# A change to a kernel

A Trainium2 kernel in raw Bass for eight cores. Each change is traced through the code before it is run; then its result is given, and at the end why.

## The inputs

From the reference program:

~~~python
kernel_name = 'mk_conv_preact_d2_conv_nchw96_61ad1a'
~~~

The reference program's inputs, by name, type and shape, before any split over the cores:

~~~text
x: float32 [2, 96, 96, 96]
L0_conv_W_in: float32 [96, 384]
L0_conv_b_in: float32 [384]
L0_conv_w_dw: float32 [192, 1, 3, 3]
L0_conv_b_dw: float32 [192]
L0_conv_A_log: float32 [768, 16]
L0_conv_Dp: float32 [768]
L0_conv_W_x: float32 [768, 38]
L0_conv_W_delta: float32 [6, 768]
L0_conv_b_delta: float32 [768]
L0_conv_ln_g: float32 [192]
L0_conv_ln_b: float32 [192]
L0_conv_W_out: float32 [192, 96]
L1_conv_xw: float32 [256, 96]
L1_conv_xb: float32 [256]
L1_conv_bcw: float32 [512, 96]
L1_conv_bcb: float32 [512]
L1_conv_dw: float32 [256, 96]
L1_conv_db: float32 [256]
L1_conv_yw: float32 [256, 256]
L1_conv_yb: float32 [256]
L1_conv_mw: float32 [256, 1024]
L1_conv_mb: float32 [256]
L1_conv_gw: float32 [256, 1024]
L1_conv_gb: float32 [256]
L1_conv_ow: float32 [96, 256]
L1_conv_ob: float32 [96]
~~~

## The kernel

This version passes the check below. Parts that the changes do not touch are left out, as marked.

~~~python
from contextlib import ExitStack
import concourse.bass as bass
from concourse import mybir
F32, F32R = mybir.dt.float32, mybir.dt.float32r
ALU = mybir.AluOpType
ACT = mybir.ActivationFunctionType
C, H, W = 96, 96, 96
L = H * W
D = 192
N = 16
EPS = 1e-5
BATCHES, CORES = 2, 8
QUARTERS = CORES // BATCHES
R4 = 4 * W
NR = L // R4
HH = H // 2
# ... lines 17 to 21 left out
T = 512
TB = T // 128
NCH = L // T
# ... lines 25 to 36 left out
STEPS = range(-N - LEAD - 1, (NCH + 1) * N)
ADD, TURN, STATS, RSTD, SHIFT, NORM, BACK, SCALE, GATE, OUT, RESIDUAL = 0, 0, 1, 1, 2, 2, 2, 3, 3, 4, 4
LATE = 0
LAST_LAG = RESIDUAL
IN_RING, N_RING, G_RING, LATE_RING = 4, 2, 3, 4
D_STEPS = (5, 7)
SC_RING = 8
H_RING, DBU_RING = 3, 3
LAT = 256
NPASS = LAT // 128
NDIR = 4
DIRS = (0, 2, 1, 3)
SW = 2 * R4
NS = L // SW
HRING, CRING = 6, 2
# ... lines 52 to 61 stand in the diff
def vmamba_then_s6(nc, x, win, wdw, wdv, v192, wxp, alog, dp, wdel, wout, w1, b1, yw, yb, wt, bm, ow, ob, const, inner,
                   pick, out):
    ctx = ExitStack()
    with ctx:
        def sb(name, shape):
            return ctx.enter_context(nc.sbuf_tensor(name, shape, F32))
        def sem(name):
            return ctx.enter_context(nc.semaphore(name))
        u_d = nc.dram_tensor("u_d", [D, L], F32).ap()
        bc_d = nc.dram_tensor("bc_d", [2, N, T], F32).ap()
        z_d = nc.dram_tensor("z_d", [D, L], F32).ap()
        yf_d = nc.dram_tensor("yf_d", [D, L], F32).ap()
        yb_d = nc.dram_tensor("yb_d", [D, L], F32).ap()
        h_d = [nc.dram_tensor(f"h{ct}_d", [NDIR, 128, L], F32).ap() for ct in range(NPASS)]
        x1_d = nc.dram_tensor("x1_d", [2, C, L], F32).ap()
        mf_d = nc.dram_tensor("mf_d", [128, 8 * 2 * LAT], F32).ap()
# ... lines 78 to 84 left out
        picked = ctx.enter_context(nc.sbuf_tensor("picked", [128, 2 * NDIR * PIECES], mybir.dt.uint32))
# ... lines 86 to 94 left out
        dsum = sb("dsum", [128, 2])
        carry = sb("carry", [128, N, KT])
        cct = sb("cct", [128, 3, TB, N])
        wo = sb("wo", [128, 2, C])
        bnst = sb("bnst", [C, NCH * 6])
        mv = sb("mv", [C, 2])
        gn = sb("gn", [C, 8])
        b1t = sb("b1t", [128, 8])
        b1s = sb("b1s", [128, 8])
        nb1 = sb("nb1", [128, 2])
        zero = sb("zero", [128, 1])
        ybt = sb("ybt", [128, 2])
        bmt = sb("bmt", [128, 4])
        bmf = sb("bmf", [128, 4])
        owt = sb("owt", [128, 2, C])
# ... lines 110 to 115 stand in the diff
        rs = sb("rs", [128, 2, TB])
        nm = sb("nm", [128, 2, TB])
        bsum = sb("bsum", [128, NDIR, 4])
        arena = sb("arena", [128, ARENA])
        arena_at = nc.sbuf_base - 4 * ARENA
        def lay(at, sizes):
            out_ = []
            for n in sizes:
                out_.append(arena[:, at:at + n])
                at += n
            assert at <= ARENA, at
            return out_
        def part_at(name, at, shape):
            return nc.alloc_sbuf_tensor_at(name, shape, F32R, offset=arena_at + 4 * at).ap()
        (xr,) = lay(0, [L])
        xr = xr[0:C, :]
        p_xp, p_wa, p_wi, p_x2, p_ac, p_us, p_z = lay(L, [PW * PW, 9 * 128, D, 2 * (HH + 2) * PW, 2 * HH * W, 2 * R4, 4 * T])
# ... lines 133 to 143 left out
        x_rows_hi = [part_at(f"x_rows_hi_{q}", at_rows + q * step, [C + 1, 6, PW]) for q in range(2)]
        x_rows_lo = [part_at(f"x_rows_lo_{q}", at_rows + (2 + q) * step, [C + 1, 6, PW]) for q in range(2)]
        taps_hi, taps_lo = (part_at(f"taps_{i}", at_taps + i * 9 * 128, [C + 1, 9, 128]) for i in range(2))
        assert at_taps + 2 * 9 * 128 <= ARENA
        (dt, du, dbu, h, bb, ab, uu, ee, ww, ll, xd, ys, sc, f_wt, f_out) = lay(0, [
            2 * KT * T, 2 * KT * T, DBU_RING * KT * T, H_RING * KT * T, 4 * T, 2 * T, 2 * 4 * T,
            2 * T, 2 * T, 2 * T, T, PAIRS * T, SC_RING * UC, 2 * 2 * LAT, 2 * LAT])
# ... lines 151 to 156 left out
        uu = uu.rearrange("p (q j t) -> p q j t", q=2, j=4)
        ys = ys.rearrange("p (k t) -> p k t", k=PAIRS)
        f_wt = f_wt.rearrange("p (k m) -> p k m", k=2)
        (o_n, o_g, o_z) = lay(L, [N_RING * TB * D, G_RING * 2 * T, LATE_RING * 2 * T])
        (o_in,) = lay(27648, [IN_RING * 4 * T])
        o_in = o_in.rearrange("p (q i j t) -> p q i j t", q=IN_RING, i=2, j=2)
        o_n = o_n.rearrange("p (q b c) -> p q b c", q=N_RING, b=TB)
        o_g, o_z = (v.rearrange("p (q j t) -> p q j t", q=q, j=2) for v, q in ((o_g, G_RING), (o_z, LATE_RING)))
        second, l_0 = lay(0, [2 * L, 2 * L])
        l_av = [v.rearrange("p (i l) -> p i l", i=2) for v in (l_0, second)]
        l_a, l_v = (l_av[0][:, 0, :], l_av[1][:, 1, :]), (l_av[0][:, 1, :], l_av[1][:, 0, :])
        l_w, l_sg, l_t, l_h, l_cp, l_x = lay(4 * L, [8 * 128, 2 * R4, 2 * R4, HRING * SW, CRING * 2 * SW, 2 * R4])
        l_sg, l_t, l_x = (v.rearrange("p (q t) -> p q t", q=2) for v in (l_sg, l_t, l_x))
        l_h = l_h.rearrange("p (q t) -> p q t", q=HRING)
        l_cp = l_cp.rearrange("p (q i t) -> p q i t", q=CRING, i=2)
# ... lines 172 to 195 stand in the diff
        ZP = (bank[4:6], bank[6:8])
        TAP_GROUPS, TAP_BANKS = ((0, 4), (4, 8), (8, 9)), (bank[0], bank[1], bank[5])
        phase_done = sem("phase_done")
        weights_in = sem("weights_in")
        yw_in = sem("yw_in")
        merge_part_in = sem("merge_part_in")
        merge_bias_copied = sem("merge_bias_copied")
        norm_weights_in = sem("norm_weights_in")
        image_in = [sem(f"image_in_{i}") for i in range(IMAGE_PIECES)]
        merge_weight_psum = sem("merge_weight_psum")
        merge_weight_copied = sem("merge_weight_copied")
        merge_bias_psum = sem("merge_bias_psum")
        merge_bias = sem("merge_bias")
        merge_weight_stored = sem("merge_weight_stored")
        stats_mean = sem("stats_mean")
# ... lines 211 to 285 left out
        l1_zero = sem("l1_zero")
        l1_psum = sem("l1_psum")
        l1_gate = sem("l1_gate")
        l1_bgate = sem("l1_bgate")
        l1_v = sem("l1_v")
        l1_scanned = sem("l1_scanned")
        l1_columns_copied = sem("l1_columns_copied")
        l1_stored = [sem(f"l1_stored_{q}") for q in range(HRING)]
        x1_stored = sem("x1_stored")
        x1_columns_copied = sem("x1_columns_copied")
        x1_columns_stored = [sem(f"x1_columns_stored_{q}") for q in range(2)]
        merge_weights_in = sem("merge_weights_in")
        weight_high = sem("weight_high")
        weight_split = sem("weight_split")
        c_weight_high = sem("c_weight_high")
# ... lines 301 to 308 stand in the diff
        y_split = sem("y_split")
        merge_psum = sem("merge_psum")
        merge_gate = sem("merge_gate")
        merge_prod = sem("merge_prod")
        merge_out_psum = sem("merge_out_psum")
        merge_out = sem("merge_out")
        out_stored = sem("out_stored")
        def barrier(eng, index):
            eng.drain().then_inc(phase_done, 1)
            eng.wait_ge(phase_done, ENGINES * (index + 1))
        def wait(eng, semaphore, count):
            if count > 0:
                eng.wait_ge(semaphore, count)
        def is_state(g):
            return 0 <= g < NCH * N
# ... lines 324 to 340 left out
        def columns(v, i, width, back=False):
            at = bass.ds(W - width - i * width if back else i * width, width)
            if len(v.shape) == 3:
# ... lines 344 to 346 left out
        scans = [(0, 0, s) for s in range(NS)]
        for s in range(NS):
            scans += [others[3 * s + 0], others[3 * s + 1], (1, 0, s), others[3 * s + 2]]
        scans += [(1, d, s) for s in range(NS) for d in range(1, NDIR)]
        turn_of = {scan: n for n, scan in enumerate(scans)}
        first_half = turn_of[0, NDIR - 1, NS - 1] + 1
        copies = [scan for scan in scans if scan[1] >= 2]
        copy_of = {scan: n for n, scan in enumerate(copies)}
        parts = [(ct, k) for ct in range(NPASS) for k in range(NDIR)]
        halves = ((0, 128), (1, 64))
        post = [*range(1, NCH - 1), 0, NCH - 1]
        def folded(c):
            return divmod(c - 1, NPASS + 1) if 1 <= c <= NDIR * (NPASS + 1) else None
# ... lines 360 to 367 left out
        block = ctx.enter_context(nc.Block())
        @block.sync
        def _(sp):
            for i, arrived in enumerate(image_in):
                at = bass.ds(i * L // IMAGE_PIECES, L // IMAGE_PIECES)
                sp.dma_start(xr[:, at], x[0, :, at]).then_inc(arrived, 16)
            sp.wait_ge(pads_zeroed, 1)
            sp.dma_start(p_xp[C:C + 1, :, :], inner.rearrange("o (h w) -> o h w", w=PW)).then_inc(edge_in, 16)
            loads = [
                (dps[:, :, :], dp), (wdl[:, :], wdel), (wo[0:128, 0, :], wout[0:128, :]), (wo[0:64, 1, :], wout[128:D, :]),
                (b1t[:, :], b1), (bmt[:, :], bm), (owt[:, :, :], ow.rearrange("(k p) c -> p k c", p=128)),
                (obt[:, :], ob), (ybt[:, :], yb), (picked[:, :], pick),
# ... lines 380 to 385 left out
            assert len(loads) == LOADS
            for to, of in loads:
                sp.dma_start(to, of).then_inc(weights_in, 16)
            def store_z(c):
                at = bass.ds(c * T, T)
# ... lines 391 to 393 left out
            def store_set(set_):
# ... lines 395 to 400 left out
                else:
                    for half in range(2):
                        sp.wait_ge(sets_silu, 3 + half)
                        rows = slice(half * HH // 2, (half + 1) * HH // 2)
                        sp.dma_start(u_d[0:128, (HH + half * HH // 2) * W:(HH + (half + 1) * HH // 2) * W],
                                     p_ac[:, 1, rows, :].rearrange("p h w -> p (h w)")).then_inc(sets_stored, 16)
            for c in range(Z_EARLY):
                store_z(c)
            for r2 in range(NR // 4):
                for q in range(2):
# ... lines 411 to 414 left out
                    sp.dma_start(u_d[0:128, bass.ds(r * R4, R4)], p_us[:, q, :]).then_inc(u_stored[q], 16)
# ... lines 416 to 423 left out
            def load_u(m):
# ... lines 425 to 427 left out
                u, fwd, bwd = uu[:, m % 2], bass.ds(m * T, T), bass.ds(L - T - m * T, T)
                for to, of in ((u[:, 0, :], u_d[0:128, fwd]), (u[0:64, 1, :], u_d[128:D, fwd]),
                               (u[:, 2, :], u_d[0:128, bwd]), (u[64:128, 3, :], u_d[128:D, bwd])):
                    sp.dma_start(to, of).then_inc(u_in[m % 2], 16)
# ... lines 432 to 434 left out
            def store_y(c):
                at = bass.ds(c * T, T)
# ... lines 437 to 447 left out
            def load_merge_part(d):
                part = wt[d * LAT:(d + 1) * LAT, :].rearrange("(k p) m -> p k m", p=128)
                wait(sp, merge_bias_copied, d)
                sp.dma_start(f_wt, part).then_inc(merge_part_in, 16)
            def store_merge_part(d, ct):
                sp.wait_ge(merge_weight_copied, NPASS * d + ct + 1)
                sp.dma_start(mf_d[:, (2 * d + ct) * 2 * LAT:(2 * d + ct + 1) * 2 * LAT], f_out).then_inc(merge_weight_stored, 16)
# ... lines 455 to 458 left out
            for c in range(NCH):
                for p in range(N // 2):
# ... lines 461 to 463 left out
                    if p == 2 and folded(c - 1) and folded(c - 1)[1] < NPASS:
# ... lines 465 to 471 left out
            def load_sums(c):
                at, q = bass.ds(post[c] * T, T), in_slot(c)
# ... lines 474 to 476 left out
                back = bass.ds(L - T - post[c] * T, T)
                for i, (of, where) in enumerate(((yf_d, at), (yb_d, back))):
                    sp.dma_start(o_in[:, q, i, 0, :], of[0:128, where]).then_inc(post_in[q], 16)
                    sp.dma_start(o_in[0:64, q, i, 1, :], of[128:D, where]).then_inc(post_in[q], 16)
# ... lines 481 to 490 left out
            def load_late(c):
                at, late = bass.ds(post[c] * T, T), c % LATE_RING
                wait(sp, post_gated, 2 * (c - LATE_RING + 1))
                sp.dma_start(o_z[:, late, 0, :], z_d[0:128, at]).then_inc(post_z_in[late], 16)
                sp.dma_start(o_z[0:64, late, 1, :], z_d[128:D, at]).then_inc(post_z_in[late], 16)
                sp.dma_start(xr[:, at], x[0, :, at]).then_inc(post_z_in[late], 16)
            turns([(ADD, load_later_sums), (LATE, load_late)])
            sp.dma_start(l_w, w1).then_inc(l1_weights_in, 16)
            barrier(sp, 2)
            sp.dma_start(x1_d[0], xr).then_inc(x1_stored, 16)
            for n, (ct, d, s) in enumerate(scans):
                for r in range(2 * n, 2 * n + 2) if n < NS else ():
                    sp.wait_ge(x1_columns_copied, r + 1)
                    sp.dma_start(x1_d[1, :, r * R4:(r + 1) * R4], l_x[:, r % 2, :]).then_inc(x1_columns_stored[r % 2], 16)
                sp.wait_ge(l1_scanned, n + 1)
                if n + 1 == first_half:
                    sp.wait_ge(merge_weight_stored, 16 * NPASS * NDIR)
                    sp.dma_start(m_w.rearrange("p k m -> p (k m)"), mf_d).then_inc(merge_weights_in, 16)
                sp.dma_start(h_d[ct][DIRS[d], :, s * SW:(s + 1) * SW], l_h[:, n % HRING, :]).then_inc(l1_stored[n % HRING], 16)
            for q in range(HRING):
                sp.wait_ge(l1_stored[q], len(scans) // HRING * 16)
# ... lines 512 to 518 stand in the diff
        def _(pool):
            pool.memset(one_row[:, :], 1.0).then_inc(row_set, 1)
            pool.memset(p_xp, 0.0).then_inc(pads_zeroed, 1)
            pool.wait_ge(taps_high, 1)
            pool.tensor_tensor(taps_lo, p_wa, taps_hi.bitcast(F32), ALU.subtract).then_inc(taps_split, 1)
            for r in range(NR // 2):
                pool.wait_ge(rows_high, r + 1)
                wait(pool, conv_psum, r - 1)
                pool.tensor_tensor(x_rows_lo[r % 2], conv_rows(r), x_rows_hi[r % 2].bitcast(F32), ALU.subtract) \
                    .then_inc(rows_split, 1)
            barrier(pool, 0)
            def times_u(m, pair):
                ks = slice(2 * pair, 2 * pair + 2)
                pool.wait_ge(dt_ready, KT * m + 2 * pair + 2)
                wait(pool, dBu_ready, 2 * N * (m - 1))
                pool.tensor_tensor(du[:, m % 2, ks, :], dt[:, m % 2, ks, :], u_of(m, pair), ALU.mult).then_inc(du_ready, 2)
            def keep_carry(g):
                n, slot = g % N, (g - 1) % H_RING
                last = h[:, slot:slot + 2, :, T - 1] if slot + 1 < H_RING else h[:, ::-2, :, T - 1]
                pool.wait_ge(scanned, KT * (g + 1))
                pool.tensor_copy(carry[:, n - 1:n + 1, :], last).then_inc(carry_kept, 2)
            def state(g):
# ... lines 541 to 545 left out
                for half in range(2):
# ... lines 547 to 549 left out
                    pool.tensor_tensor(dbu[:, g % DBU_RING, ks, :], du[:, c % 2, ks, :], b, ALU.mult).then_inc(dBu_ready, 1)
            for step in STEPS:
                if is_state(step - 1) and step % 2 == 0:
                    keep_carry(step - 1)
                if is_state(step + 1):
                    state(step + 1)
                if (made := piece(step, DU_AT)) and made[1] % 2:
                    times_u(made[0], made[1] // 2)
            barrier(pool, 1)
            def gate(c):
                pool.wait_ge(post_z_in[c % LATE_RING], 48 * (c // LATE_RING + 1))
                for j, n_ in halves:
                    pool.wait_ge(post_scaled, 2 * c + j + 1)
                    norm = o_g[0:n_, c % G_RING, j, :]
                    pool.tensor_tensor(norm, norm, o_z[0:n_, c % LATE_RING, j, :], ALU.mult).then_inc(post_gated, 1)
            turns([(GATE, gate)])
            barrier(pool, 2)
            for r in range(NR):
# ... lines 568 to 597 stand in the diff
            for to, of in ((cst[:, :], const), (vec[:, :], v192), (wz[:, :], win[0:C, D:2 * D]), (aneg[:, :], alog)):
                act.dma_start(to, of).then_inc(norm_weights_in, 16)
            act.dma_start(p_wi, win[:, 0:D]).then_inc(conv_weights_in, 16)
            act.dma_start(taps[:, :, :], wdv).then_inc(conv_weights_in, 16)
            act.dma_start(tap_row, wdw[:, 0:128].unsqueeze(0)).then_inc(conv_weights_in, 16)
            act.wait_ge(norm_weights_in, 64)
            act.activation(aneg[:, :], aneg[:, :], ACT.Exp).then_inc(A_exped, 1)
            act.preload_act_table(ACT.Sqrt)
            def group_std(i):
                act.wait_ge(group_psum, 2 * i + 2)
                act.activation(gn[:, 5:6], WB[0][0:C, 1:2], ACT.Sqrt, bias=eps[0:C, :]).then_inc(group_deviation, 1)
            group_std(0)
            act.preload_act_table(ACT.Silu)
            act.wait_ge(z_weights, 1)
            act.wait_ge(pads_zeroed, 1)
            for i in range(IMAGE_PIECES // 2, IMAGE_PIECES):
                act.wait_ge(image_in[i], 16)
            act.activation(p_xp[0:C, HH + 1:H + 1, 1:W + 1], xr[:, HH * W:L].rearrange("c (h w) -> c h w", w=W), ACT.Identity,
# ... lines 616 to 622 left out
            def silu_set(set_):
                for half in range(2):
                    act.wait_ge(tap_added, set_ * 18 + 17 + half)
                    rows = p_ac[:, set_, half * HH // 2:(half + 1) * HH // 2, :]
                    act.activation(rows, rows, ACT.Silu, bias=vec[:, 7 - set_:8 - set_]).then_inc(sets_silu, 1)
            def high_rows(r):
                wait(act, conv_psum, r - 1)
                act.copy(x_rows_hi[r % 2], conv_rows(r)).then_inc(rows_high, 1)
            def copy_projection(i):
                act.wait_ge(projection_psum, i + 1)
                act.copy(p_x2[:, i // XB, i % XB * XR:(i % XB + 1) * XR, :],
# ... lines 634 to 639 left out
            act.copy(taps_hi, p_wa).then_inc(taps_high, 1)
# ... lines 641 to 657 left out
            def copy_xdbl(m):
# ... lines 659 to 661 left out
                act.copy(xd[0:XC, :], MIX[0:XC, :]).then_inc(xdbl_copied, 1)
            def reverse_rest(m):
                act.wait_ge(u_in[m % 2], 64 * (m // 2 + 1))
                act.copy(uu[64:128, m % 2, 1, :], uu[64:128, m % 2, 3, ::-1]).then_inc(u_reversed, 1)
            def copy_c(m):
# ... lines 667 to 669 left out
                act.copy(cct[:, m % 3, :, :], turned).then_inc(C_turned, 1)
# ... lines 671 to 688 left out
            def scale_block(g, b):
                c, n = divmod(g, N)
                use = TB * g + b
                if n == 0:
                    act.wait_ge(C_turned, c + 1)
                act.wait_ge(h_turned, use + 1)
                wait(act, y_added, use - SC_RING + 1)
                act.activation(sc[:, use % SC_RING, :], P[b % 2][:, 0:UC], ACT.Copy, scale=cct[:, c % 3, b, n:n + 1]) \
                    .then_inc(y_scaled, 1)
            def copy_y(c, pair):
# ... lines 699 to 701 left out
                act.copy(ys[:, pair, :], Y[pair][:, :]).then_inc(y_copied, 1)
            def copy_fold(c):
                d, ct = folded(c)
                if ct < NPASS:
                    act.wait_ge(merge_weight_psum, NPASS * d + ct + 1)
                    wait(act, merge_weight_stored, 16 * (NPASS * d + ct))
                    act.copy(f_out, MIX[:, :]).then_inc(merge_weight_copied, 1)
                else:
                    act.wait_ge(merge_bias_psum, d + 1)
                    act.copy(bsum[:, d, :], MIX[:, 0:4]).then_inc(merge_bias_copied, 1)
# ... lines 712 to 777 left out
            def copy_columns(ct, d, s):
                n = copy_of[ct, d, s]
                act.wait_ge(l1_v, (ct + 1) * NR)
                act.wait_ge(l1_gate, (ct + 1) * NR)
                if n >= CRING:
                    act.wait_ge(l1_scanned, turn_of[copies[n - CRING]] + 1)
                act.copy(l_cp[:, n % CRING, :, :].rearrange("p i (w h) -> p i w h", h=H),
                         columns(l_av[ct], s, SW // H, d == 3)).then_inc(l1_columns_copied, 1)
            for r in range(NR):
                gates(0, r)
            gates(1, 0)
            gates(1, 1)
            for s in range(NS):
                copy_columns(0, 2, s)
                copy_columns(0, 3, s)
                for r in range(2 * s + 2, 2 * s + 4):
                    if r < NR:
                        gates(1, r)
# ... lines 796 to 817 stand in the diff
                    high_x(m + 1)
                    high_part(m + 1)
                for j in range(2):
                    act.wait_ge(merge_psum, 4 * m + 2 * j + 1)
                    wait(act, merge_prod, 2 * (m - 1) + j + 1)
                    act.activation(m_g[:, j, :], bank[2 * j][:, 0:TM], ACT.Sigmoid, bias=bmf[:, 2 + j:3 + j]) \
                        .then_inc(merge_gate, 1)
            barrier(act, 4)
        @block.vector
        def _(dve):
            for i in range(IMAGE_PIECES):
                dve.wait_ge(image_in[i], 16)
                for c in range(i * NCH // IMAGE_PIECES, (i + 1) * NCH // IMAGE_PIECES):
                    dve.bn_stats(bnst[:, 6 * c:6 * c + 6], xr[:, c * T:(c + 1) * T])
            def group_norm(i):
# ... lines 833 to 837 left out
                dve.tensor_tensor(gn[:, 1:2], mv[:, 0:1], gn[:, 0:1], ALU.subtract)
                dve.drain()
                dve.scalar_tensor_tensor(gn[:, 2:3], gn[:, 1:2], gn[:, 1:2], mv[:, 1:2], ALU.mult, ALU.add) \
# ... lines 841 to 844 left out
                dve.scalar_tensor_tensor(gn[:, 4:5], gn[:, 0:1], -1.0, gn[:, 3:4], ALU.mult, ALU.mult)
# ... lines 846 to 848 left out
            dve.tensor_scalar(wzs[:, :], wz[:, :], gn[:, 3:4], None, ALU.mult).then_inc(z_weights, 1)
            dve.wait_ge(pads_zeroed, 1)
            dve.tensor_scalar(p_xp[0:C, 1:HH + 1, 1:W + 1], xr[:, 0:HH * W].rearrange("c (h w) -> c h w", w=W), gn[:, 3:4],
                              gn[:, 4:5], ALU.mult, ALU.add).then_inc(padded_ready, 1)
# ... lines 853 to 857 left out
            for b, (first, last) in enumerate(TAP_GROUPS):
                dve.wait_ge(taps_spread, b + 1)
                spread = TAP_BANKS[b][0:C + 1, 0:(last - first) * 128].rearrange("p (t d) -> p t d", d=128)
                dve.tensor_tensor(p_wa[:, first:last, :], spread,
                                  p_wi[:, 0:128].unsqueeze(1).broadcast_to([C + 1, last - first, 128]), ALU.mult) \
                    .then_inc(conv_weights_ready, 1)
            for set_ in range(2):
                dve.wait_ge(projection_copied, XB * (set_ + 1))
                for tap in range(9):
                    for half in range(2):
                        r0, n_ = half * HH // 2, HH // 2
                        rows = p_ac[:, set_, r0:r0 + n_, :]
                        moved = p_x2[:, set_, r0 + tap // 3:r0 + tap // 3 + n_, tap % 3:tap % 3 + W]
                        if tap == 0:
                            dve.tensor_scalar(rows, moved, taps[:, set_, 0:1], None, ALU.mult).then_inc(tap_added, 1)
                        else:
                            dve.wait_ge(tap_added, set_ * 18 + (tap - 1) * 2 + half + 1)
                            dve.scalar_tensor_tensor(rows, moved, taps[:, set_, tap:tap + 1], rows, ALU.mult, ALU.add) \
                                .then_inc(tap_added, 1)
                if set_ == 0:
                    dve.wait_ge(weights_in, 16 * LOADS)
                    dve.tensor_tensor(wx[:, 0, :, :], wx[:, 0, :, :], wx[:, 1, :, :], ALU.add)
                    dve.tensor_scalar(wdl[:, :], wdl[:, :], 0.5, None, ALU.mult)
# ... lines 881 to 884 left out
                    for j in range(2):
                        dve.tensor_scalar(dg[:, j, :], ident, dsum[:, j:j + 1], None, ALU.mult)
                    dve.wait_ge(A_exped, 1)
                    dve.tensor_scalar(aneg[:, :], aneg[:, :], -1.0, None, ALU.mult)
# ... lines 889 to 901 left out
            def scan(g, k):
# ... lines 903 to 908 left out
                dve.tensor_tensor_scan(h[:, g % H_RING, k, :], DA[k % 2][:, :], dbu[:, g % DBU_RING, k, :], carry[:, n, k:k + 1],
                                       ALU.mult, ALU.add).then_inc(scanned, 1)
# ... lines 911 to 931 left out
            def shift(c):
                dve.wait_ge(post_rstd, c + 1)
                wait(dve, post_norm, TB * (c - 1))
                dve.scalar_tensor_tensor(nm[:, c % 2, :], tm[:, c % 2, :, 0], -1.0, rs[:, c % 2, :], ALU.mult, ALU.mult) \
                    .then_inc(post_shift, 1)
            def add_residual(c):
                x1 = xr[:, post[c] * T:(post[c] + 1) * T]
                dve.wait_ge(post_out, c + 1)
                dve.wait_ge(post_z_in[c % LATE_RING], 48 * (c // LATE_RING + 1))
                dve.tensor_tensor(x1, bank[6 + c % 2][0:C, :], x1, ALU.add).then_inc(x1_ready, 1)
            def statistics(c):
                dve.wait_ge(x1_ready, c + 1)
                dve.bn_stats(bnst[:, c * 6:(c + 1) * 6], xr[:, post[c] * T:(post[c] + 1) * T])
            turns([(SHIFT, shift), (ADD, add_ways), (STATS, token_statistics), (RESIDUAL, add_residual), (RESIDUAL, statistics)])
            barrier(dve, 2)
            group_norm(1)
            dve.wait_ge(l1_weights_in, 16)
            dve.tensor_scalar(l_w, l_w, gn[:, 3:4], None, ALU.mult).then_inc(l1_weights_scaled, 1)
            dve.wait_ge(l1_bias_psum, 1)
            dve.tensor_tensor(b1s[:, :], b1t[:, :], WB[1][:, 0:8], ALU.subtract)
# ... lines 952 to 957 stand in the diff
                _, b_psum, x_psum = bank[i % 2 * 3:i % 2 * 3 + 3]
                dve.wait_ge(l1_gate, i + 1)
                dve.wait_ge(l1_psum, 3 * i + 2)
                dve.scalar_tensor_tensor(l_t[:, i % 2, :], b_psum[:, 0:R4], b1s[:, 4 + ct:5 + ct],
                                         l_sg[:, i % 2, :], ALU.add, ALU.mult).then_inc(l1_bgate, 1)
                dve.wait_ge(l1_bgate, i + 1)
                dve.wait_ge(l1_psum, 3 * i + 3)
                dve.scalar_tensor_tensor(l_v[ct][:, at], x_psum[:, 0:R4], b1s[:, 2 + ct:3 + ct],
                                         l_t[:, i % 2, :], ALU.add, ALU.mult).then_inc(l1_v, 1)
            def scan(ct, d, s):
                n, at = turn_of[ct, d, s], slice(s * SW, (s + 1) * SW)
                before = turn_of[ct, d, s - 1] if s else None
                wait(dve, l1_stored[n % HRING], 16 * (n // HRING))
                wait(dve, l1_scanned, max(n - 1, before + 1 if s else 0))
                start = l_h[:, before % HRING, SW - 1:SW] if s else zero[:, :]
# ... lines 973 to 979 left out
                dve.tensor_tensor_scan(l_h[:, n % HRING, :], a, v, start, ALU.mult, ALU.add).then_inc(l1_scanned, 1)
# ... lines 981 to 983 left out
                scan(0, 0, s)
            dve.wait_ge(x1_stored, 16)
            dve.wait_ge(x1_columns_copied, NR)
            for s in range(NS):
                inputs(1, 2 * s)
                scan(0, 1, s)
                inputs(1, 2 * s + 1)
                scan(0, 2, s)
                scan(1, 0, s)
                scan(0, 3, s)
            for s in range(NS):
                for d in range(1, NDIR):
                    scan(1, d, s)
            dve.wait_ge(merge_bias_copied, NDIR)
# ... lines 998 to 1024 stand in the diff
                    if n >= 2:
                        low_part(m, n - 2)
                low_part(m, 2 * NDIR - 2)
# ... lines 1028 to 1034 stand in the diff
                if m + 1 < PIECES:
                    low_x(m + 1)
                    times_c(m + 1)
                if m:
                    close(m - 1)
                for j in range(2):
                    dve.wait_ge(merge_gate, 2 * m + j + 1)
                    dve.wait_ge(merge_psum, 4 * m + 2 * j + 2)
                    dve.scalar_tensor_tensor(m_p[:, j, :], bank[2 * j + 1][:, 0:TM], bmf[:, j:j + 1], m_g[:, j, :],
                                             ALU.add, ALU.mult).then_inc(merge_prod, 1)
            close(PIECES - 1)
            barrier(dve, 4)
        @block.tensor
        def _(pe):
            def group_norm(i):
# ... lines 1050 to 1058 left out
            def spread_taps():
                pe.wait_ge(conv_weights_in, 48)
                pe.wait_ge(row_set, 1)
                for (first, last), to in zip(TAP_GROUPS, TAP_BANKS):
                    pe.matmul(to[0:C + 1, 0:(last - first) * 128], one_row[0:1, 0:C + 1],
                              tap_row[:, first:last, :].rearrange("p t d -> p (t d)"), start=True, stop=True) \
# ... lines 1065 to 1095 left out
            for r2 in range(NR // 4):
                for q in range(2):
# ... lines 1098 to 1102 left out
                    for tap in range(9):
                        hi, lo = taps_hi[:, tap, :], taps_lo[:, tap, :]
                        xh, xl = (v[q][:, tap // 3:tap // 3 + 4, tap % 3:tap % 3 + W] for v in (x_rows_hi, x_rows_lo))
                        for i, (w, x_) in enumerate(((hi, xh), (hi, xl), (lo, xh))):
                            mm = pe.matmul(bank[q][:, 0:R4], w, x_, start=(tap + i == 0), stop=(tap == 8 and i == 2))
# ... lines 1108 to 1130 left out
            def start_fold(c):
# ... lines 1132 to 1135 left out
                if ct < NPASS:
                    pe.matmul(MIX[:, :], f_yw[:, 0, ct * 128:ct * 128 + 128], f_wt[:, 0, :], start=True, stop=False)
            def finish_fold(c):
                d, ct = folded(c)
                if ct < NPASS:
# ... lines 1141 to 1148 left out
            def folds_copied(c):
                if folded(c):
                    d, ct = folded(c)
                    wait(pe, merge_weight_copied, NPASS * d + min(ct + 1, NPASS))
                    wait(pe, merge_bias_copied, d + (ct == NPASS))
# ... lines 1154 to 1162 left out
            def turn(to, of, first):
                return pe.matmul(to, of, ident, start=first, stop=True, is_transpose=True, skip_group_check=True)
            def turn_h(g, b):
# ... lines 1166 to 1168 left out
                for k in range(KT):
                    to = P[b % 2][:, k // 2 * 128:(k // 2 + 1) * 128]
                    mm = turn(to, h[:, g % H_RING, k, at], k == 0)
                mm.then_inc(h_turned, 1)
            def add_block(g, b):
                c, n = divmod(g, N)
                use = TB * g + b
                pe.wait_ge(y_scaled, use + 1)
                for pair in range(PAIRS):
                    if n == 0 and b == 0:
                        wait(pe, y_copied, PAIRS * (c - 1) + pair + 1 if c else 0)
                    mm = turn(Y[pair][:, b * 128:(b + 1) * 128], sc[:, use % SC_RING, pair * 128:(pair + 1) * 128],
# ... lines 1181 to 1214 left out
            def over_channels(to, w, v):
                pe.matmul(to, w[0], v[:, 0, :], start=True, stop=False)
                return pe.matmul(to, w[1], v[0:64, 1, :], start=False, stop=True)
            def turn_sums(c):
                wait(pe, post_norm, TB * (c - 1))
                for b in range(TB):
                    to = bank[c % 2 * 2 + b // 2]
                    for j, n_ in halves:
# ... lines 1223 to 1225 left out
                        mm = pe.matmul(to[:, col:col + n_], o_in[0:n_, in_slot(c), 0, j, b * 128:(b + 1) * 128],
# ... lines 1227 to 1243 left out
            group_norm(1)
            pe.wait_ge(l1_weights_scaled, 1)
            def gate_bias():
                for j in range(8):
                    mm = pe.matmul(WB[1][:, j:j + 1], l_w[:, j * 128:(j + 1) * 128], gn[:, 0:1], start=True, stop=True)
                mm.then_inc(l1_bias_psum, 1)
            for ct in range(NPASS):
                for r in range(NR):
                    i = ct * NR + r
                    if i == 2:
                        gate_bias()
                    wait(pe, l1_gate, i - 1)
                    wait(pe, l1_v, i - 1)
                    for j, part in enumerate((0, 2, 1)):
                        w = 2 * part + ct
# ... lines 1259 to 1265 stand in the diff
                for n in range(first, last):
                    ct, k = parts[n]
                    d, use = DIRS.index(k), 2 * NDIR * m + n
                    hi, lo = (w[:, ct * 128:(ct + 1) * 128] for w in (c_hi, c_lo))
                    xh, xl = (v[:, d, ::-1 if d % 2 else 1] for v in (x_hi, x_lo))
                    wait(pe, merge_y, use - 2)
                    for i, (w, x_) in enumerate(((hi, xh), (hi, xl), (lo, xh))):
                        mm = pe.matmul(bank[5 + use % 3][:, 0:TM], w, x_, start=(i == 0), stop=(i == 2))
                    mm.then_inc(merge_c_psum, 1)
            def mix(m, j):
                wait(pe, merge_prod if j % 2 else merge_gate, 2 * (m - 1) + j // 2 + 1)
# ... lines 1277 to 1284 stand in the diff
                mm.then_inc(merge_psum, 1)
            def project(m):
                pe.wait_ge(merge_prod, 2 * m + 2)
                wait(pe, merge_out, m)
                for j in range(2):
                    mm = pe.matmul(bank[4][0:C, 0:TM], owt[:, j, :], m_p[:, j, :], start=(j == 0), stop=(j == 1))
                mm.then_inc(merge_out_psum, 1)
            c_after = ((0, 3), (3, 6), (6, 8), (8, 8))
            project_c(0, 0, 2 * NDIR)
            for m in range(PIECES):
                for j in range(4):
                    mix(m, j)
                    if m + 1 < PIECES:
                        project_c(m + 1, *c_after[j])
                    if m and j == 0:
                        project(m - 1)
            project(PIECES - 1)
            barrier(pe, 4)
def kernel(**inputs):
# ... lines 1304 to 1309 left out
    def tiles(a, n):
        out = np.zeros((n * 128,), f)
        out[:a.shape[0]] = a
# ... lines 1313 to 1360 left out
    x = np.ascontiguousarray(v["x"].reshape(BATCHES, 1, C, L))
    row, k = np.arange(128)[:, None], np.arange(NDIR)
    picks = []
    for quarter in range(QUARTERS):
        columns = [(k * 128 + row) * QUARTERS * PIECES + quarter * PIECES + piece for piece in range(PIECES)]
        for piece in range(PIECES):
            at = np.where(k % 2, QUARTERS * PIECES - 1 - quarter * PIECES - piece, quarter * PIECES + piece)
            columns.append(((k // 2) * C + np.minimum(row, C - 1)) * QUARTERS * PIECES + at)
        picks.append(np.concatenate(columns, 1).astype(np.uint32))
# ... lines 1370 to 1372 left out
    args = [nc.dram_tensor(name, a.shape, _mybir.dt.from_np(a.dtype), kind="ExternalInput").ap()
# ... lines 1374 to 1379 left out
~~~

## The check

Each version is built for the chip and then run in the instruction-level simulator with its race detector on. The run must end, and the outputs must be finite and agree with the reference within bounds. A version can fail by a data race, a semaphore race, a deadlock, NaN or inf, wrong values, a read of memory that it has not written, or a refusal by the build. The simulator fills memory that was never written with NaN and refuses most reads of bytes that still belong to an earlier tile. The race detector takes semaphore waits and drains, with what follows from them, as order. Queue order serves between TensorE's matmuls and transposes, except in the row-tile case below; on another engine it does not order a compute instruction's write after an earlier compute instruction's read, whatever the distance. It also counts as data races, when nothing orders them, two engines on one PSUM bank and 32-partition quadrant, reads included; two matmuls from different row tiles of one tiling mode into one bank and quadrant; and two Pool instructions in which different Q7 cores both read or both write the same 16 partitions, the cores being counted from each operand's start partition. A wait on an engine's compute instruction covers its earlier compute instructions. Most reads of SBUF or PSUM bytes last written under another tensor's name are refused, padding included.

## Change 1, to the kernel above

~~~diff
--- before.py
+++ after.py
@@ -52,10 +52,10 @@
 LQ = L // QUARTERS
 PIECES = 6
 TM = LQ // PIECES
-YRING = 3
+HALF_PIECES = PIECES // 2
 K_ID, K_REV, K_GM, K_MEAN, K_EPS, K_ONE = 0, 128, 256, 256 + C, 384 + C, 385 + C
 K_END = K_ONE + 1
-ARENA = 48000
+ARENA = 48640
 IMAGE_PIECES = 6
 FOLD_STEP = N - 1
 ENGINES = 5
@@ -110,6 +110,7 @@
         obt = sb("obt", [C, 1])
         f_yw = sb("f_yw", [128, 2, LAT])
         one_row = sb("one_row", [1, 128])
+        picked_thirds = ctx.enter_context(nc.sbuf_tensor("picked_thirds", [128, 2 * NDIR * PIECES], mybir.dt.uint32))
         dg = sb("dg", [128, 2, 128])
         st = sb("st", [128, TB, 6])
         tm = sb("tm", [128, 2, TB, 2])
@@ -172,24 +173,34 @@
         l_w, l_x = l_w[0:C, :], l_x[0:C]
         PIECE, WEIGHTS = NDIR * TM, 8 * 2 * LAT
         at_first, at_tail = 2 * L, 4 * L + 8 * 128
-        m_w, _, _, *early = lay(at_first, [WEIGHTS] * 3 + [PIECE] * 4)
+        at_y, HALF_LOAD = at_first + 2 * WEIGHTS, HALF_PIECES * PIECE
+        x_late, y0_late, y1_all = lay(0, [HALF_LOAD, HALF_LOAD, 2 * HALF_LOAD])
+        _, m_w, y0_early, x_early = lay(at_first, [WEIGHTS, WEIGHTS, HALF_LOAD, HALF_LOAD])
+        at_c = at_y + 2 * HALF_LOAD
+        _, _, _, m_g, m_p = lay(at_tail, [PIECE, 2 * PIECE, 2 * PIECE, 2 * TM, 2 * TM])
+        at_x_hi, at_y_hi, at_x_lo = at_tail, at_tail + PIECE, at_tail + 5 * PIECE + 4 * TM
+        assert at_c + 2 * LAT <= 4 * L and at_x_lo + PIECE <= ARENA
         m_w = m_w.rearrange("p (k m) -> p k m", k=8)
-        w_hi, w_lo = (part_at(f"w_{i}", at_first + (1 + i) * WEIGHTS, [128, 8, 2 * LAT]) for i in range(2))
-        late = lay(0, [PIECE] * (PIECES + 2 * YRING - 4))
-        *x_early, y_early = (v.rearrange("p (k t) -> p k t", k=NDIR) for v in early)
-        late = [v.rearrange("p (k t) -> p k t", k=NDIR) for v in late]
-        x_late, y0_late, y1_late = late[:PIECES - 3], late[PIECES - 3:PIECES - 3 + YRING - 1], late[-YRING:]
-        m_x = [v[0:C] for v in (*x_early, *x_late)]
-        m_y = [y_early, *y0_late], y1_late
-        m_g, m_p = (v.rearrange("p (j t) -> p j t", j=2) for v in lay(at_tail, [2 * TM, 2 * TM]))
-        at_y_hi, at_y_lo = at_tail + 4 * TM, len(late) * PIECE
-        y_hi, y_lo = ([part_at(f"y_{i}_{q}", at + q * 2 * PIECE, [128, 2 * NDIR, TM]) for q in range(2)]
-                      for i, at in enumerate((at_y_hi, at_y_lo)))
-        assert at_y_hi + 4 * PIECE <= ARENA and at_y_lo + 4 * PIECE <= at_first
+        w_hi, w_lo = (part_at(f"w_{i}", at_first + i * WEIGHTS, [128, 8, 2 * LAT]) for i in range(2))
+        y1_halves = y1_all.rearrange("p (s k t) -> s p k t", s=2, k=NDIR)
+        y_half = [[v.rearrange("p (k t) -> p k t", k=NDIR) for v in (y0_early, y0_late)], [y1_halves[0], y1_halves[1]]]
+        y_low = [[part_at(f"y_low_{ct}_{s}", at, [128, NDIR, HALF_PIECES * TM]) for s, at in enumerate(at_)]
+                 for ct, at_ in enumerate(((at_y, HALF_LOAD), (2 * HALF_LOAD, 3 * HALF_LOAD)))]
+        y_hi = [part_at(f"y_hi_{q}", at_y_hi + q * 2 * PIECE, [128, 2 * NDIR, TM]) for q in range(2)]
+        m_g, m_p = (v.rearrange("p (j t) -> p j t", j=2) for v in (m_g, m_p))
+        x_half = [v[0:C].rearrange("p (k t) -> p k t", k=NDIR) for v in (x_early, x_late)]
+        x_hi, x_lo = (part_at(f"x_{i}", at, [C, NDIR, TM]) for i, at in enumerate((at_x_hi, at_x_lo)))
         c_weights = l_w[:, 3 * LAT:4 * LAT]
-        x_hi, x_lo = (part_at(f"x_{i}", at_first + i * PIECE, [C, NDIR, TM]) for i in range(2))
-        c_hi, c_lo = (part_at(f"c_{i}", at_first + 2 * PIECE + i * LAT, [C, LAT]) for i in range(2))
-        assert 2 * PIECE + 2 * LAT <= WEIGHTS
+        c_hi, c_lo = (part_at(f"c_{i}", at_c + i * LAT, [C, LAT]) for i in range(2))
+        def by_ways(v):
+            return v.rearrange("p (e o) t -> p e o t", o=2)
+        def x_piece(m):
+            m, v, last = m % HALF_PIECES, x_half[m // HALF_PIECES], 2 * HALF_PIECES - 1
+            return v.rearrange("p (e o) (u t) -> p e (o u) t", o=2, t=TM)[:, :, m:last - m + 1:last - 2 * m, :]
+        def x_out(m):
+            return x_half[m // HALF_PIECES][:, 0, m % HALF_PIECES * TM:(m % HALF_PIECES + 1) * TM]
+        def y_piece(of, ct, m, k):
+            return of[ct][m // HALF_PIECES][:, k, m % HALF_PIECES * TM:(m % HALF_PIECES + 1) * TM]
         bank = [ctx.enter_context(nc.psum_tensor(f"bank{i}", [128, T], F32)) for i in range(8)]
         P, DA, Y, MIX = bank[0:2], bank[2:4], bank[4:7], bank[7]
         WB = bank[6:8]
@@ -301,8 +312,9 @@
         c_weight_split = sem("c_weight_split")
         x1_high = sem("x1_high")
         x1_split = sem("x1_split")
-        merge_in = [[sem(f"merge_in_{ct}_{p}") for p in range(PIECES)] for ct in range(NPASS)]
-        merge_x1_in = [sem(f"merge_x1_in_{p}") for p in range(PIECES)]
+        thirds = sem("thirds")
+        merge_in = [[sem(f"merge_in_{ct}_{p}") for p in range((2, 4)[ct])] for ct in range(NPASS)]
+        merge_x1_in = [sem(f"merge_x1_in_{p}") for p in range(2)]
         merge_c_psum = sem("merge_c_psum")
         merge_y = sem("merge_y")
         y_high = sem("y_high")
@@ -512,7 +524,7 @@
             barrier(sp, 3)
             for m in range(PIECES):
                 sp.wait_ge(merge_out, m + 1)
-                sp.dma_start(out[0, :, m * TM:(m + 1) * TM], m_x[m][:, 0, :]).then_inc(out_stored, 16)
+                sp.dma_start(out[0, :, m * TM:(m + 1) * TM], x_out(m)).then_inc(out_stored, 16)
             barrier(sp, 4)
             sp.wait_ge(out_stored, 16 * PIECES)
         @block.gpsimd
@@ -568,30 +580,34 @@
                 wait(pool, x1_columns_stored[r % 2], 16 * (r // 2))
                 pool.tensor_copy(l_x[:, r % 2, :].rearrange("p (w h) -> p w h", h=H), columns(xr, r, R4 // H)) \
                     .then_inc(x1_columns_copied, 1)
-            rows_h = [of.rearrange("d m (q t) -> (d m q) t", t=TM) for of in h_d]
-            rows_x = x1_d.rearrange("o c (q t) -> (o c q) t", t=TM)
-            def gather(to, rows, column, arrived):
-                numbers = bass.IndirectOffsetOnAxis(ap=picked[0:to.shape[0], column:column + 1], axis=0)
-                pool.indirect_dma_start(to, None, rows, numbers).then_inc(arrived, 16)
+            def gather(to, of, pieces, column, arrived):
+                rows = of.rearrange("o c (q t) -> (o c q) t", t=pieces * TM)
+                numbers = (picked if pieces == 1 else picked_thirds)[0:to.shape[0], column:column + 1]
+                pool.indirect_dma_start(to, None, rows, bass.IndirectOffsetOnAxis(ap=numbers, axis=0)).then_inc(arrived, 16)
             def gather_states(ct, s):
-                wait(pool, y_split, 2 * NDIR * (s - YRING + 1))
                 for k in range(NDIR):
-                    gather(m_y[ct][s % YRING][:, k, :], rows_h[ct], s * NDIR + k, merge_in[ct][s])
+                    gather(y_half[ct][s][:, k, :], h_d[ct], HALF_PIECES, s * HALF_PIECES * NDIR + k, merge_in[ct][-1 if s else 0])
+            def gather_second(m):
+                for k in range(NDIR):
+                    gather(y_piece(y_half, 1, m, k), h_d[1], 1, m * NDIR + k, merge_in[1][m])
+            def gather_x1(s):
+                for d in range(NDIR):
+                    lowest = (s + 1) * HALF_PIECES - 1 if d % 2 else s * HALF_PIECES
+                    gather(x_half[s][:, d, :], x1_d, HALF_PIECES, (PIECES + lowest) * NDIR + d, merge_x1_in[s])
             pool.wait_ge(l1_scanned, first_half)
             for q in range(HRING):
                 pool.wait_ge(l1_stored[q], 16 * len(range(q, first_half, HRING)))
                 wait(pool, x1_columns_stored[q % 2], 16 * (NR // 2))
             pool.wait_ge(x1_stored, 16)
-            def gather_first_half(s):
-                for d in range(NDIR):
-                    gather(m_x[s][:, d, :], rows_x, (PIECES + s) * NDIR + d, merge_x1_in[s])
-                gather_states(0, s)
-            gather_first_half(0)
+            pool.wait_ge(thirds, 1)
+            gather_x1(0)
+            gather_states(0, 0)
             barrier(pool, 3)
-            gather_states(1, 0)
-            for s in range(1, PIECES):
-                gather_first_half(s)
-                gather_states(1, s)
+            for m in range(HALF_PIECES):
+                gather_second(m)
+            gather_x1(1)
+            gather_states(0, 1)
+            gather_states(1, 1)
             barrier(pool, 4)
         @block.scalar
         def _(act):
@@ -796,22 +812,22 @@
             for s in range(NS):
                 for d in (2, 3):
                     copy_columns(1, d, s)
+            act.copy(c_hi, c_weights).then_inc(c_weight_high, 1)
+            def high_x(m):
+                act.wait_ge(merge_x1_in[m // HALF_PIECES], 16 * NDIR)
+                wait(act, merge_c_psum, 2 * NDIR * m)
+                act.copy(by_ways(x_hi), x_piece(m)).then_inc(x1_high, 1)
+            act.wait_ge(l1_scanned, len(scans))
+            high_x(0)
             act.wait_ge(merge_weights_in, 16)
             for i in range(2 * NDIR):
                 act.copy(w_hi[:, i, :], m_w[:, i, :]).then_inc(weight_high, 1)
-            act.wait_ge(weight_split, 2 * NDIR)
-            act.copy(c_hi, c_weights).then_inc(c_weight_high, 1)
-            def high_x(m):
-                act.wait_ge(merge_x1_in[m], 16 * NDIR)
-                wait(act, merge_c_psum, 2 * NDIR * m)
-                act.copy(x_hi, m_x[m]).then_inc(x1_high, 1)
-            high_x(0)
             barrier(act, 3)
             def high_part(m):
                 wait(act, merge_psum, 4 * (m - 1))
                 for n, (ct, k) in enumerate(parts):
                     act.wait_ge(merge_y, 2 * NDIR * m + n + 1)
-                    act.copy(y_hi[m % 2][:, n, :], m_y[ct][m % YRING][:, k, :]).then_inc(y_high, 1)
+                    act.copy(y_hi[m % 2][:, n, :], y_piece(y_half, ct, m, k)).then_inc(y_high, 1)
             high_part(0)
             for m in range(PIECES):
                 if m + 1 < PIECES:
@@ -952,6 +968,7 @@
             dve.drain()
             dve.tensor_scalar(nb1[:, :], b1s[:, 0:2], -1.0, None, ALU.mult).then_inc(l1_bias, 1)
             dve.memset(zero[:, :], 0.0).then_inc(l1_zero, 1)
+            dve.tensor_scalar(picked_thirds[:, :], picked[:, :], 1 / 3, None, ALU.mult).then_inc(thirds, 1)
             dve.wait_ge(l1_zero, 1)
             def inputs(ct, r):
                 i, at = ct * NR + r, slice(r * R4, (r + 1) * R4)
@@ -998,27 +1015,27 @@
             for d in range(NDIR):
                 wait(dve, merge_bias, d)
                 dve.tensor_tensor(bmf[:, :], bsum[:, d, :], bmf[:, :] if d else bmt[:, :], ALU.add).then_inc(merge_bias, 1)
-            for i in range(2 * NDIR):
-                dve.wait_ge(weight_high, i + 1)
-                dve.tensor_tensor(w_lo[:, i, :], m_w[:, i, :], w_hi[:, i, :].bitcast(F32), ALU.subtract) \
-                    .then_inc(weight_split, 1)
             dve.wait_ge(c_weight_high, 1)
             dve.tensor_tensor(c_lo, c_weights, c_hi.bitcast(F32), ALU.subtract).then_inc(c_weight_split, 1)
             def low_x(m):
                 dve.wait_ge(x1_high, m + 1)
                 wait(dve, merge_c_psum, 2 * NDIR * m)
-                dve.tensor_tensor(x_lo, m_x[m], x_hi.bitcast(F32), ALU.subtract).then_inc(x1_split, 1)
+                dve.tensor_tensor(by_ways(x_lo), x_piece(m), by_ways(x_hi).bitcast(F32), ALU.subtract).then_inc(x1_split, 1)
             low_x(0)
+            for i in range(2 * NDIR):
+                dve.wait_ge(weight_high, i + 1)
+                dve.tensor_tensor(w_lo[:, i, :], m_w[:, i, :], w_hi[:, i, :].bitcast(F32), ALU.subtract) \
+                    .then_inc(weight_split, 1)
             barrier(dve, 3)
             def low_part(m, n):
                 ct, k = parts[n]
                 dve.wait_ge(y_high, 2 * NDIR * m + n + 1)
-                dve.tensor_tensor(y_lo[m % 2][:, n, :], m_y[ct][m % YRING][:, k, :], y_hi[m % 2][:, n, :].bitcast(F32),
+                dve.tensor_tensor(y_piece(y_low, ct, m, k), y_piece(y_half, ct, m, k), y_hi[m % 2][:, n, :].bitcast(F32),
                                   ALU.subtract).then_inc(y_split, 1)
             def times_c(m):
                 for n, (ct, k) in enumerate(parts):
-                    y, use = m_y[ct][m % YRING][:, k, :], 2 * NDIR * m + n
-                    dve.wait_ge(merge_in[ct][m], 16 * NDIR)
+                    y, use = y_piece(y_half, ct, m, k), 2 * NDIR * m + n
+                    dve.wait_ge(merge_in[ct][min(m, HALF_PIECES) if ct else m // HALF_PIECES], 16 * NDIR)
                     dve.wait_ge(merge_c_psum, use + 1)
                     dve.scalar_tensor_tensor(y, bank[5 + use % 3][:, 0:TM], b1s[:, 6 + ct:7 + ct], y,
                                              ALU.add, ALU.mult).then_inc(merge_y, 1)
@@ -1028,7 +1045,7 @@
                 low_part(m, 2 * NDIR - 1)
             def close(m):
                 dve.wait_ge(merge_out_psum, m + 1)
-                x_ = m_x[m][:, 0, :]
+                x_ = x_out(m)
                 dve.scalar_tensor_tensor(x_, bank[4][0:C, 0:TM], obt[:, 0:1], x_, ALU.add, ALU.add).then_inc(merge_out, 1)
             times_c(0)
             for m in range(PIECES):
@@ -1259,7 +1276,6 @@
                         pe.matmul(bank[i % 2 * 3 + j][:, 0:R4], l_w[:, w * 128:(w + 1) * 128],
                                   xr[:, r * R4:(r + 1) * R4], start=True, stop=True).then_inc(l1_psum, 1)
             barrier(pe, 3)
-            pe.wait_ge(weight_split, 2 * NDIR)
             pe.wait_ge(c_weight_split, 1)
             def project_c(m, first, last):
                 pe.wait_ge(x1_split, m + 1)
@@ -1277,8 +1293,9 @@
                 col = (LAT if j % 2 == 0 else 0) + (j // 2) * 128
                 for n, (ct, k) in enumerate(parts):
                     hi, lo = (w[:, 2 * k + ct, col:col + 128] for w in (w_hi, w_lo))
-                    yh, yl = y_hi[m % 2][:, n, :], y_lo[m % 2][:, n, :]
+                    yh, yl = y_hi[m % 2][:, n, :], y_piece(y_low, ct, m, k)
                     if j == 0:
+                        pe.wait_ge(weight_split, 2 * NDIR)
                         pe.wait_ge(y_split, 2 * NDIR * m + n + 1)
                     for i, (w, y) in enumerate(((hi, yh), (hi, yl), (lo, yh))):
                         mm = pe.matmul(bank[j][:, 0:TM], w, y, start=(n + i == 0), stop=(n == 2 * NDIR - 1 and i == 2))
~~~

### Trace

1. Hunks in order.
- Constants: `YRING` goes, `HALF_PIECES` = 3, `ARENA` 48000 to 48640.
- `picked_thirds`: new uint32 tensor, 48 columns.
- Merge layout: new addresses for m_w, w_hi/w_lo, y_half, y_low, y_hi, x_half, x_hi/x_lo, c_hi/c_lo, m_g, m_p, plus helpers.
- Semaphores: `thirds`; `merge_in` has 2 and 4, `merge_x1_in` has 2.
- SP: the output is read from `x_out(m)`.
- Pool: gathers of three pieces, except ct 1's first half.
- ACT: c_hi and high_x(0) move ahead of the weights.
- DVE: writes `picked_thirds`; c_lo and low_x precede the weight split; low parts go in place.
- PE: the `weight_split` wait moves into mix.

2. Layout numbers. L=9216, TM=384, PIECE=1536, WEIGHTS=4096, HALF_LOAD=4608, at_first=18432, at_tail=37888.
- x_late 0–4608, y0_late 4608–9216, y1_all 9216–18432.
- w_hi 18432–22528, m_w and w_lo both 22528–26624.
- y0_early 26624–31232, x_early 31232–35840, c_hi/c_lo 35840–36352, below 4L=36864.
- x_hi 37888–39424, y_hi 39424–45568, m_g to 46336, m_p to 47104, x_lo 47104–48640, exactly ARENA.

Growth is 2560 + 192 bytes. The full SBUF total cannot be formed, as several allocations are left out. 4·48640 is a multiple of 32, and the base is derived from `nc.sbuf_base`.

3. Are the gather numbers right? State columns hold `(k*128+row)*24 + quarter*6 + piece`. For pieces 0 and 3 this is a multiple of 3, and a third is `(k*128+row)*8 + 2*quarter + s`, the right row of width 1152. For x, odd d uses `lowest` = 2 or 5, where at = 21−6q or 18−6q, again multiples of 3. Even d uses pieces 0 and 3. Columns `(PIECES+lowest)*NDIR+d` match the concatenation order.

Can `1 / 3` in fp32 miss? The constant is (1/3)(1+2^-25), so 3q times it is q(1+2^-25). The error q·2^-25 stays below half an ulp of q, so it rounds to q exactly. Values stay under 12288, well below 2^24, where the Trainium skill's Vector page says integers are exact. The immediate is fp32 whatever the tensor dtype. Entries that are not multiples of 3 are never used by a wide gather.

`picked` arrived under the earlier `dve.wait_ge(weights_in, 16 * LOADS)`. Pool waits `thirds` before its first gather.

4. Does `x_piece` choose the right pieces? The merged axis has six entries of 384 per pair of ways. m=0 slices 0:6:5, entries 0 and 5; m=1 slices 1:5:3, entries 1 and 4; m=2 slices 2:4:1, entries 2 and 3. An odd way holds pieces 2, 1, 0, so piece m sits at u = 2−m: entries 5, 4, 3. This agrees. For m=3..5 the modulo repeats the pattern on x_late. `x_out` uses way 0, which is not flipped. The operand has three free dimensions (e, way, t), which fits a 3-D pattern; x_hi viewed `by_ways` has the same shape [96,2,2,384].

5. Are early writes safe over the scan buffers? l_av[0] is 18432–36864 and l_av[1] is 0–18432. Pool waits `l1_scanned` ≥ first_half = 12+48 = 60, so every ct 0 scan is done and, through the scans' inputs, its column copies. x_early and y0_early lie in that region. m_w is loaded by SP after scan 60 as well.

c_hi now has no `merge_weights_in` wait before it. Is ACT late enough? Its last copy_columns has n=47 and waits for the scan of copies[45], a (1,3,10) scan, which comes after scan 60. The ct 0 data under 35840–36352 is dead by then.

6. x_hi covers l_sg and l_t. `act.wait_ge(l1_scanned, len(scans))` (96) covers all earlier DVE work on them. x_lo covers l_x. DVE waits `x1_high`, ACT waited `merge_x1_in[0]`, and Pool issued that gather after waiting for both `x1_columns_stored` totals and producing l_x itself. That chain orders the stores' reads. y_hi, m_g and m_p cover l_h and l_cp and are first written after barrier 3, which SP enters only after all `l1_stored` totals. x_late, y0_late and y1_all are also gathered after barrier 3.

7. In-place splits under two names. w_lo[i] overwrites m_w[i]: ACT read it before `weight_high` i+1, DVE reads it in the same instruction, element for element, and later reads use w_lo. Slices i are disjoint. y_low piece (ct,m,k) overwrites y_half's same bytes: ct 0 at 26624 and 4608, ct 1 at 9216 and 13824, with the same [4,1152] rows. times_c wrote it, ACT copied it after `merge_y`, and low_part waits `y_high`. Nothing reads y_half there again. Gathers in flight for other pieces touch different bytes, and no low buffer is reused, so no PE read is overwritten.

8. Semaphores. gather_states(0,0) and (0,1) raise merge_in[0][0] and [1] to 64; gather_second(0..2) raise merge_in[1][0..2]; (1,1) raises [3]. times_c waits on index m//3 for ct 0 and min(m,3) for ct 1, each for 64, the complete sum of four DMAs. This meets the DMA page's rule in the Trainium skill that only the full count shows landed data. merge_x1_in[m//3] likewise.

9. Can the new order deadlock? ACT: c_hi, all scans, high_x(0), eight weights, barrier 3. DVE: scans, biases, c_lo, low_x(0), eight weight subtractions, barrier 3. Each wait meets an earlier producer. Pool issues gather_x1(0) before barrier 3, and SP loads m_w within its scan loop. PE's `weight_split` wait is satisfied before barrier 3.

10. Reuse across pieces. x_hi and x_lo for m wait `merge_c_psum` 8m, all products of m−1. y_hi for m waits `merge_psum` 4(m−1), all mixes through m−2. close(m) writes x_out(m), after `merge_out_psum`, which follows PE's `x1_split` wait and so low_x(m)'s read. SP stores after `merge_out`. PSUM banks are unchanged.

11. One remaining doubt is the builder's handling of `"p (s k t) -> s p k t"`, which puts the partition axis second until an index removes s. The result is a plain [128,4,1152] operand with partitions first, so the hardware rule on dim 0 is met.

12. No fault follows from the printed lines. The riskiest access is x_lo over l_x before barrier 3, closed by `wait(pool, x1_columns_stored[q % 2], 16 * (NR // 2))` through `merge_x1_in` and `x1_high`. Residual risk lies in the space total and the view of y1_all. The forecast is a pass.

Verdict before the run: it passes the check (chance of passing: 82 in 100).

### Result

The version was refused by the build.

~~~text
AssertionError: Cannot rearrange SBTensorHandle or PSumTensorHandle across different partitions
  line 1393, in kernel: vmamba_then_s6(nc, *args, y)
  line 185, in vmamba_then_s6: y1_halves = y1_all.rearrange("p (s k t) -> s p k t", s=2, k=NDIR)
~~~

## Trying a fix

Step 11 left this doubt open: the message refuses line 185, where `s` precedes `p` in the view of `y1_all`, before any index removes `s`. A repair must supply two partition-first halves. Taking them from `lay` keeps every address; the other printed new views keep `p` first.

~~~diff
--- before.py
+++ after.py
@@ -175,5 +175,5 @@
         at_first, at_tail = 2 * L, 4 * L + 8 * 128
         at_y, HALF_LOAD = at_first + 2 * WEIGHTS, HALF_PIECES * PIECE
-        x_late, y0_late, y1_all = lay(0, [HALF_LOAD, HALF_LOAD, 2 * HALF_LOAD])
+        x_late, y0_late, y1_first, y1_second = lay(0, [HALF_LOAD] * 4)
         _, m_w, y0_early, x_early = lay(at_first, [WEIGHTS, WEIGHTS, HALF_LOAD, HALF_LOAD])
         at_c = at_y + 2 * HALF_LOAD
@@ -183,6 +183,6 @@
         m_w = m_w.rearrange("p (k m) -> p k m", k=8)
         w_hi, w_lo = (part_at(f"w_{i}", at_first + i * WEIGHTS, [128, 8, 2 * LAT]) for i in range(2))
-        y1_halves = y1_all.rearrange("p (s k t) -> s p k t", s=2, k=NDIR)
-        y_half = [[v.rearrange("p (k t) -> p k t", k=NDIR) for v in (y0_early, y0_late)], [y1_halves[0], y1_halves[1]]]
+        y_half = [[v.rearrange("p (k t) -> p k t", k=NDIR) for v in of]
+                  for of in ((y0_early, y0_late), (y1_first, y1_second))]
         y_low = [[part_at(f"y_low_{ct}_{s}", at, [128, NDIR, HALF_PIECES * TM]) for s, at in enumerate(at_)]
                  for ct, at_ in enumerate(((at_y, HALF_LOAD), (2 * HALF_LOAD, 3 * HALF_LOAD)))]
~~~

The halves of ct 1 start at 9216 and 13824, the same words as before and the same as `y_low`, and each is split only along its free dimension, as the halves of ct 0 are. No count or wait changes. The risk is a second fault that the refusal hid: the uint32 multiplication by `1 / 3`, the merged view in `x_piece`, or an order around the reused arena. The trace found each of these sound, so a pass is likely. Chance of passing: 83 in 100.

The patched version passed the check.

The run confirms that with `y1_first` and `y1_second` the version builds and passes the whole check, so no second fault that the check can find was hidden behind the refusal; it was not run on a chip. The patch cures the fault for the check. It gives up no part of the change and no overlap, since addresses, counts and waits are the same. Both edits are one repair, and the printed code shows no other place to mend.

## Why change 1 failed

The deciding rule is the builder's, and it comes from the message: a `rearrange` of an `SBTensorHandle` or `PSumTensorHandle`, as this raw Bass kernel's arena is, must leave the partitions as the first axis of its own result, whatever a later index would drop. The Trainium skill's SBUF page gives the related rule that an operand takes its partitions from dim 0 alone. Before the change each gathered x or y buffer of the merge was its own part from `lay`, viewed with `"p (k t) -> p k t"`.

On a chip. The build refuses this version, so no program exists and nothing reaches a chip.

The trace in hindsight. Step 11 went wrong. It named the exact pattern, `"p (s k t) -> s p k t"`, but closed the doubt on the final operand: "The result is a plain [128,4,1152] operand with partitions first". It assumed that only the operand an instruction receives is judged. Step 12 therefore drew a false conclusion in "No fault follows from the printed lines", although it listed the view of `y1_all` as residual risk, and the forecast of a pass fell with it.

Every other printed rearrange of an SBUF view keeps `p` (or `c`) in front; patterns that move the leading axis, such as `"(k p) m -> p k m"`, are applied to DRAM tensors. That contrast was visible in the code.

Step 4 holds, but it leaves unsaid that the helper's chained split and slice must also be accepted by the builder. The patched version leaves that helper unchanged, so it does build. Step 2's end of the arena holds too: 47104 + 1536 = 48640. The space total that step 2 could not form is settled by the pass.

To carry over. When a change adds a `rearrange` on an SBUF or PSUM tensor, check that the partition axis stays first in the output pattern itself, even where a following index would drop the axis in front of it. Splitting the allocation, or viewing each part separately, gives the same bytes with `p` leading.
